# A change to a kernel

A Trainium2 kernel in raw Bass. Each change is traced through the code before it is run; then its result is given, and at the end why.

## The inputs

From the reference program:

~~~python
kernel_name = 'mk_vit_tower_postln_d1_tok_img768_r4_7d75a7'
~~~

The reference program's inputs, by name, type and shape:

~~~text
x: float32 [64, 3, 224, 224]
L0_tok_cls_token: float32 [1, 1, 192]
L0_tok_W: float32 [192, 6912]
L0_tok_b: float32 [192]
L0_attn_W_attn: float32 [192, 576]
L0_attn_b_attn: float32 [576]
L0_attn_W_proj: float32 [192, 192]
L0_attn_b_proj: float32 [192]
L0_ffn_ln1_g: float32 [192]
L0_ffn_ln1_b: float32 [192]
L0_ffn_qkv_w: float32 [576, 192]
L0_ffn_proj_w: float32 [192, 192]
L0_ffn_proj_b: float32 [192]
L0_ffn_ln2_g: float32 [192]
L0_ffn_ln2_b: float32 [192]
L0_ffn_gate_w: float32 [8, 192]
L0_ffn_gate_b: float32 [8]
L0_ffn_w1: float32 [8, 768, 192]
L0_ffn_b1: float32 [8, 768]
L0_ffn_w2: float32 [8, 192, 768]
L0_ffn_b2: float32 [8, 192]
~~~

## The kernel

This version passes the check below. Parts that the changes do not touch are left out, as marked.

~~~python
from contextlib import ExitStack
import numpy as np
import concourse.bass as bass
from concourse import mybir
F32 = mybir.dt.float32
I32 = mybir.dt.int32
ALU = mybir.AluOpType
ACT = mybir.ActivationFunctionType
AX_X = mybir.AxisListType.X
P = 128
BATCH, CHANNELS, SIDE = 64, 3, 224
IMGS = BATCH * CHANNELS
# ... lines 13 to 19 left out
DIM = 192
# ... lines 21 to 29 left out
KH = DIM // 2
# ... lines 31 to 38 left out
EXPERTS, HIDDEN, TOPK = 8, 768, 2
HT = HIDDEN // P
REST = DIM - P
W1_COLS = HIDDEN + HIDDEN // 2 + HT
TT = -(-TOKENS // P)
TPAD = TT * P
TC = 3 * P
NC = TT // 3
# ... lines 47 to 49 left out
def constants():
# ... lines 51 to 94 left out
    return {"dft": dft, "rank_row": np.ascontiguousarray(rank_row), "swaps": swaps, "rank": rank, "causal": causal, "spread": spread, "own_v": own_v, "identity": np.eye(P, dtype=np.float32),
# ... lines 96 to 99 left out
            "before": (n[:, None] < n[None, :]).astype(np.float32), "all_ones": np.ones((P, P), np.float32),
# ... lines 101 to 108 left out
def pipeline(eng, step, first, loops, end):
    for t in range(first):
        step(t, t)
    for start, stop, unroll in loops:
        with eng.Fori(start // unroll, stop // unroll) as body:
            for j in range(unroll):
                step(body * unroll + j, start + j)
        first = stop
    for t in range(first, end):
        step(t, t)
# ... lines 119 to 135 left out
def spectrum(nc, ctx, sem, xh, table, dft_in, power, w_tok, wt, wt_in, load_constants):
    sb = lambda name, shape, dt=F32: ctx.enter_context(nc.sbuf_tensor(name, shape, dt))
# ... lines 138 to 163 left out
    def program_sync(sp):
# ... lines 165 to 177 left out
        all_but_one, last_row = slice(0, FREQ - 1), slice(FREQ - 1, FREQ)
# ... lines 179 to 207 left out
    def program_pool(pool):
        def fold_group(g, j):
            pool.wait_ge(img_in[j % Y_RING], g // Y_RING * 16 + 16)
            at_least(pool, dft1_done, (g - FOLD_RING + 1) * UPG)
            pool.tensor_tensor(fold[:, j % FOLD_RING, 0], img[:, j % Y_RING, 0], img[:, j % Y_RING, 1], ALU.add
                               ).then_inc(fold_done, 1)
        def sum_group(g, j):
            pool.wait_ge(sq_done, UPG * (g + 1))
            at_least(pool, root_done, g - SS_RING + 1)
            for s in range(2):
                last = pool.tensor_tensor(ss[:, j % SS_RING, s], uv[:, j % UV_RING, s, :, 0:FREQ],
                                          uv[:, j % UV_RING, 1 - s, :, FREQ:PAIR], ALU.add)
            last.then_inc(ss_done, UPG)
        def step(t, j):
# ... lines 222 to 226 left out
        pipeline(pool, step, BODY_G, [(BODY_G, GROUPS, BODY_G)], GROUPS + SUM_LAG)
    def program_tensor(pe):
        pe.wait_ge(dft_in_s, 16)
        def first_dft(u, j):
# ... lines 231 to 234 left out
            for i in range(2):
                for chunk in range(2):
                    for part in range(2):
                        x0 = ((j % UPG) * 2 + i) * SIDE + chunk * HALF
                        col = chunk * PAIR + part * FREQ
                        last = pe.matmul(ps1[0:HALF, j % 2, i, col:col + FREQ],
                                         fold[:, j // UPG % FOLD_RING, part, x0:x0 + HALF],
                                         dft[:, part * FREQ:(part + 1) * FREQ], start=True, stop=True)
            last.then_inc(dft1_done, 1)
        def second_dft(u, j):
# ... lines 245 to 249 left out
            for part in range(2):
                last = pe.matmul(out[:, :, part * FREQ:(part + 1) * FREQ], dft[:, FREQ:PAIR],
                                 src[:, 1, :, (1 - part) * FREQ:(2 - part) * FREQ], start=True, stop=True)
            last.then_inc(dft2_done, 1)
        def step(t, j):
# ... lines 255 to 258 left out
        pipeline(pe, step, BODY_U, [(BODY_U, UNITS, BODY_U)], UNITS + S2_LAG)
    def program_scalar(act):
# ... lines 261 to 283 left out
        def step(t, j):
# ... lines 285 to 293 left out
        pipeline(act, step, BODY_U, [(BODY_U, UNITS, BODY_U)], UNITS + RT)
    def program_vector(dve):
        def fold_columns(u, j):
# ... lines 297 to 299 left out
            for part, op in ((0, ALU.add), (1, ALU.subtract)):
                last = dve.tensor_tensor(folded[:, j % A_RING, part], near, far[:, j % 2], op)
            last.then_inc(folded_done, 1)
        def fold_odd(g, j):
            dve.wait_ge(img_in[j % Y_RING], g // Y_RING * 16 + 16)
            at_least(dve, dft1_done, (g - FOLD_RING + 1) * UPG)
            dve.tensor_tensor(fold[:, j % FOLD_RING, 1], img[:, j % Y_RING, 0], img[:, j % Y_RING, 1], ALU.subtract
                              ).then_inc(odd_fold, 1)
        def combine(u, j):
# ... lines 309 to 313 left out
            for part, op in ((0, ALU.subtract), (1, ALU.add)):
                last = dve.tensor_tensor(uv[:, j // UPG % UV_RING, part, i0:i0 + 2, :], even, odd[:, j % 2], op)
            last.then_inc(uv_done, 1)
        ODD = S2_LAG
        def step(t, j):
# ... lines 319 to 325 left out
        pipeline(dve, step, BODY_U, [(BODY_U, UNITS - BODY_U, BODY_U)], UNITS + ODD)
    return program_sync, program_pool, program_tensor, program_scalar, program_vector, stored, root_done
def tokens_of_rings(nc, ctx, sem, rank_row, swaps, index_in, a, table, raw, wt, wt_in, x_all, spare, W, xT, spectrum_done):
    ps = W["psum"]
    sb = lambda name, shape, dt=F32: ctx.enter_context(nc.sbuf_tensor(name, shape, dt))
# ... lines 331 to 361 left out
    def by_pairs(eng, step):
        def pair(q, jq):
            for chunk in range(CHUNKS):
                step(q * CHUNKS + chunk, jq * CHUNKS + chunk, q)
        pipeline(eng, pair, 2, [(2, PAIRS, 2)], PAIRS)
    FINISH_AT, TURN_AT, COPY_AT, PROJECT_AT, K_AT, Q_AT, CLS_TURN_AT = 2, 3, 5, 6, 7, 8, 3
    def program_sync(sp):
        spectrum_done(sp)
        for dst, src in ((ring_pos[:, :, :], a["ring_pos"]), (b_tok[:, :], a["b_tok"].to_broadcast([P, DIM])),
                         (cls[:, :], a["cls"].to_broadcast([BATCH, DIM])),
                         (cls_pos[:, :], a["cls_pos"].to_broadcast([BATCH, DIM]))):
# ... lines 373 to 377 left out
        ones = a["all_ones"].rearrange("(h p) n -> h (p n)", h=2)[:, 0:xT.shape[2]]
# ... lines 379 to 386 left out
    def program_pool(pool):
# ... lines 388 to 396 left out
        def step(n, j):
# ... lines 398 to 409 left out
        for n in range(STEPS):
            step(n, n)
# ... lines 412 to 415 left out
    def program_tensor(pe):
# ... lines 417 to 440 left out
        def step(n, j, pair):
# ... lines 442 to 458 left out
        for n in range(STEPS):
            step(n, n, n // CHUNKS)
        turn(PAIRS, PAIRS)
        busy_work(pe, W, ps[:, 7, :], 1)
        project(PAIRS, PAIRS)
        busy_work(pe, W, ps[:, 7, :], 3)
    def program_scalar(act):
        def batch_copies(b, j):
# ... lines 467 to 472 left out
            part = ps[0:KH, 2, 0:2 * P].rearrange("p (h n) -> p h n", h=2)[:, :, 0:n]
            act.activation(lanes_at(first, count), part.rearrange("p h (s b) -> p h s b", b=BATCH), ACT.Copy)
            at_least(act, batch_mm, b)
            act.activation(batchT[0:KH, j % 2, :, 0:n], part, ACT.Copy).then_inc(batch_set, 1)
        def batch_q(b, j):
# ... lines 478 to 481 left out
            part = ps[0:KH, 3, 0:2 * P].rearrange("p (h n) -> p h n", h=2)[:, :, 0:n]
            act.activation(by_position(q_all, first, count), part.rearrange("p h (s b) -> p h s b", b=BATCH), ACT.Copy
# ... lines 484 to 491 left out
        def step(n, j, pair):
# ... lines 493 to 509 left out
        by_pairs(act, step)
        batch_copies(PAIRS, PAIRS)
        batch_q(PAIRS, PAIRS)
    def program_vector(dve):
# ... lines 514 to 517 left out
        dve.tensor_tensor(cls[:, :], cls[:, :], cls_pos[:, :], ALU.add).then_inc(cls_set, 1)
        dve.tensor_tensor(ring_pos[:, :, :], ring_pos[:, :, :], b_tok[:, None, :].to_broadcast([P, BINS // 2, DIM]),
                          ALU.add).then_inc(adds_set, 1)
        dve.wait_ge(adds_set, 1)
        def finish(q, j):
            dve.wait_ge(points_used, (q + 1) * CHUNKS)
            dve.tensor_tensor(tok[:, bass.ds(q, 1), :], ps[:, j % 2, None, 0:DIM], ring_pos[:, bass.ds(q, 1), :], ALU.add
                              ).then_inc(tok_out, 1)
        def batch_k(b, h):
# ... lines 527 to 530 left out
            part = ps[0:KH, 4, h * P:h * P + n].rearrange("p (s b) -> p s b", b=BATCH)
            dve.tensor_tensor(by_position(k_own[:, h], first, count),
                              part[:, None, :, :].to_broadcast([KH, HPH, count, BATCH]),
                              W["own"][:, :, None, None].to_broadcast([KH, HPH, count, BATCH]), ALU.mult).then_inc(k_out, 1)
        def join_ends(t):
            at_least(dve, patch_stored[t % 2], t // 2 * 16)
            for e in range(2):
                dve.wait_ge(ends_scaled_done, 2 * t + e + 1)
                dve.scalar_tensor_tensor(
# ... lines 540 to 543 left out
                    op0=ALU.mult, op1=ALU.add).then_inc(patch_done, 1)
        def step(n, j, pair):
            if isinstance(n, int) and j == PATCH_AT:
                for t in range(PATCHES):
                    join_ends(t)
            dve.wait_ge(scaled_done, n + 1)
            at_least(dve, points_used, n - SWAPPED + 1)
            for half in range(2):
                kept = rows[:, j % RING, half, :].rearrange("p (d b) -> p d b", b=BATCH)
                other = scaled[:, j % SCALED, half, :].rearrange("p (d b) -> p d b", b=BATCH)
                last = dve.scalar_tensor_tensor(out=points[:, j % SWAPPED].rearrange("p c s h b -> p (c s) h b")[:, :, half, :],
                                                in0=kept, scalar=swaps[:, 1, bass.ds(2 * n + half, 1)], in1=other,
                                                op0=ALU.mult, op1=ALU.add)
            last.then_inc(points_done, 1)
            q, chunk = j // CHUNKS, j % CHUNKS
            if q >= 1 and chunk == FINISH_AT:
                finish(pair - 1, q - 1)
            for h in range(2):
                if chunk == K_AT + h:
                    batch_k(pair, h)
        by_pairs(dve, step)
        finish(PAIRS - 1, PAIRS - 1)
        for h in range(2):
            batch_k(PAIRS, h)
    def done(eng):
        eng.wait_ge(cls_stored, 16)
        eng.wait_ge(tok_stored, 32)
        eng.wait_ge(turned, PAIRS + 1)
    return program_sync, program_pool, program_tensor, program_scalar, program_vector, done, store_tokens
def busy_work(pe, W, bank, count):
    wide = bank.rearrange("p (r n) -> p r n", n=P)
    for _ in range(count):
        pe.matmul(wide, W["identity"], W["all_ones"][:, None, :].to_broadcast([P, 4, P]), start=True, stop=True)
class Chain:
    def __init__(self, eng, sem, per):
        self.eng, self.sem, self.per = eng, sem, per
    def begin(self, item):
        self.base, self.n = item * self.per, 0
    def did(self, ins):
        self.n += 1
        return ins.then_inc(self.sem, 1)
    def wait(self):
        self.eng.wait_ge(self.sem, self.base + self.n)
    def end(self):
        assert self.n == self.per, self.n
def attention_buffers(sb, space):
    sizes = [AUNITS // 2 * UI * DIM, 2 * 2 * DIM, 4 * 2 * HEADS * SEQ, 2 * LANES * P, 2 * 2 * DIM]
    at = [sum(sizes[:n]) for n in range(6)]
    v_half = lambda buf: buf.rearrange("p (u r g e) -> p u r g e", u=AUNITS // 2, g=2, r=LANES)
    return {
        "v_own": [v_half(space[0:HS, at[0]:at[1]]), v_half(sb("v_own", [HS, sizes[0]])[:])],
        "v": space[:, at[1]:at[2]].rearrange("p (r n) -> p r n", r=2),
        "s": space[:, at[2]:at[3]].rearrange("p (r h t) -> p r h t", r=4, t=SEQ),
        "pT": space[0:HS, at[3]:at[4]].rearrange("p (r n) -> p r n", r=2),
        "o": space[:, at[4]:at[5]].rearrange("p (r h d) -> p r h d", r=2, d=HEAD),
# ... lines 599 to 605 left out
def inverse_root(pool, W, var, sem, done_before):
    pool.tensor_scalar(var, var, EPS, None, ALU.add).then_inc(sem, 1)
    pool.wait_ge(sem, done_before + 1)
    pool.tensor_tensor(var, var, W["minus_half"][:, :, None].to_broadcast([P, var.shape[1], 1]), ALU.pow
# ... lines 610 to 612 left out
        last = dve.bn_stats(st[:, t, :], x[:, t, :])
# ... lines 614 to 616 left out
        last = dve.bn_aggr(mv[:, t, :], st[:, t, :])
    last.then_inc(sem, 1)
def normalise(dve, c, x, mv, out, powed, sem):
    dve.wait_ge(powed, 2 * (c + 1))
    for t in range(c * 3, c * 3 + 3):
        last = dve.tensor_scalar(out[:, t, :], x[:, t, :], mv[:, t, 0:1], mv[:, t, 1:2], ALU.subtract, ALU.mult)
    last.then_inc(sem, 1)
def attention(sem, name, W, B, layer, raw, x_all, ready):
    S = lambda n: sem(f"{name}_{n}")
    psum = W["psum"]
# ... lines 627 to 632 left out
    SCORE_BANK, TURN_BANK, VALUE_BANK, V_BANK, BACK_BANK, OWN_BANK = 0, 1, 2, 3, 3, 4
    X_BANK, QK_BANK, OUT_BANK = 4, (6, 7, 1, 2), 4
    raw_in = [S(f"raw_in{c}") for c in range(NC)] if not L1 else None
    x_tr, xT_done, qk_mm, q_act, k_dve = [S(n) if L1 else None for n in ("x_tr", "xT", "qk_mm", "q_act", "k_dve")]
    v_mm, v_out, own_mm, v_done = S("v_mm"), S("v_out"), S("own_mm"), S("v_done")
    t_tr, tT_done, twice = [S(n) if L1 else None for n in ("t_tr", "tT", "twice")]
    stat0, pow0 = [S(n) if not L1 else None for n in ("stat0", "pow0")]
    xin_done = W["xin_done"]
    sc_mm, maxed, less, exped, summed = S("sc"), S("maxed"), S("less"), S("exp"), S("sum")
    p_tr, pT_done, av, o_done, o_tr, oT_done = S("p_tr"), S("pT"), S("av"), S("o"), S("o_tr"), S("oT")
    proj, z_done, stat1, pow1, normed = S("proj"), S("z"), S("stat1"), S("pow1"), S("normed")
    lanes = xT[0:KH].rearrange("p h (b s) -> p h b s", s=LANE)
    def images_of(c):
        first, last = [min(BATCH, n * TC // SEQ) for n in (c, c + 1)]
        return first, BATCH if c == NC - 1 else last
# ... lines 648 to 656 left out
    def qk_complete(eng):
        if L1:
            eng.wait_ge(q_act, NC * 2)
            eng.wait_ge(k_dve, NC * 2)
# ... lines 661 to 677 left out
    def program_sync(sp):
        if not L1:
            ready(sp)
            for c in range(NC):
# ... lines 682 to 684 left out
            sp.dma_start(x_all[0:TAIL, TT - 1, :], raw[SHARE_T * P:TOKENS, :]).then_inc(raw_in[NC - 1], 16)
# ... lines 686 to 689 left out
    def program_pool(pool):
        pool.wait_ge(W["in"], W["in_n"])
        pool.wait_ge(W["fills_set"], 2)
        for c in range(NC if L1 else NC + 1):
            if c < NC:
# ... lines 695 to 699 left out
            if L1:
                pool.wait_ge(z_done, 3 * (c + 1))
                part = slice(c * 3, c * 3 + 3)
                pool.tensor_tensor(x_all[:, part, :], z[:, part, :], x_all[:, part, :], ALU.add).then_inc(twice, 1)
    def program_tensor(pe):
# ... lines 705 to 725 left out
        def project_v(u):
            if L1:
                pe.wait_ge(xT_done, 2 * min(NC, -(-(u + 1) * UT // TC)))
# ... lines 729 to 737 left out
        def own_values(u):
            pe.wait_ge(v_out, u + 1)
            at_least(pe, v_done, u)
            for r in range(LANES):
                lane = slice(r * LANE, r * LANE + SEQ)
# ... lines 743 to 764 left out
        def values(u):
# ... lines 766 to 768 left out
            for g in range(2):
                for h in range(2):
                    for r in range(LANES):
                        at = (g * 2 + h) * P + r * LANE
                        last = pe.matmul(psum[r * LANE:(r + 1) * LANE, VALUE_BANK, (g * 2 + h) * KH:(g * 2 + h + 1) * KH],
# ... lines 774 to 779 left out
            at_least(pe, oT_done, u)
            for n in range(LANES):
                last = pe.transpose(psum[0:KH, BACK_BANK, n * P:(n + 1) * P],
                                    o[:, u % 2, n * HPH:(n + 1) * HPH, :].rearrange("p h d -> p (h d)"), W["identity"])
            last.then_inc(o_tr, 1)
        def out_projection(t):
            if t == 0:
                pe.wait_ge(W["pads_set"], 17)
                pe.wait_ge(v_done, G)
            pe.wait_ge(oT_done, output_units(t))
            at_least(pe, z_done, t - 3)
            for h in range(2):
                last = pe.matmul(psum[:, OUT_BANK + t % 4, 0:DIM], xT[0:KH + h, h, t * P:(t + 1) * P],
                                 W["wp"][0:KH + h, h, :], start=(h == 0), stop=(h == 1))
            last.then_inc(proj, 1)
        def t_transposes(c):
            pe.wait_ge(normed, c + 1)
            at_least(pe, tT_done, 2 * c)
            for h in range(2):
                for i in range(3):
                    last = pe.transpose(psum[0:KH, h, i * P:(i + 1) * P],
                                        W["normed"][:, c * 3 + i, h * KH:(h + 1) * KH], W["identity"])
            last.then_inc(t_tr, 1)
        def router_logits(c):
            pe.wait_ge(tT_done, 2 * (c + 1))
            for t in range(c * 3, c * 3 + 3):
                for h in range(2):
                    last = pe.matmul(psum[:, 2, t * EXPERTS:(t + 1) * EXPERTS], W["tT"][:, h, t * P:(t + 1) * P],
                                     W["gate"][:, h, :], start=(h == 0), stop=(h == 1))
            last.then_inc(W["logits_mm"], 1)
        if L1:
            x_transposes(0)
            x_transposes(1)
            projections(0)
            x_transposes(2)
            projections(1)
            projections(2)
        else:
            pe.wait_ge(W["pads_set"], 17)
            qk_complete(pe)
        by_units([(1, scores), (0, project_v), (1, own_values), (2, p_transposes), (3, values), (4, o_transposes)],
                 out_projection)
        if L1:
            pe.wait_ge(less, G)
            pe.wait_ge(o_done, G)
# ... lines 825 to 830 stand in the diff
    def program_scalar(act):
        act.wait_ge(W["in"], W["in_n"])
        def copy_xT(c):
            for h in range(2):
                act.wait_ge(x_tr, 2 * c + h + 1)
                for at, img, count, pos, n in lane_parts(c):
                    last = act.activation(lanes[:, h, img:img + count, pos:pos + n],
                                          psum[0:KH, X_BANK + h, at:at + count * n].rearrange("p (b s) -> p b s", s=n),
                                          ACT.Identity, scale=W["g1"][:, h:h + 1], bias=W["b1"][:, h:h + 1])
                last.then_inc(xT_done, 1)
        def copy_q(c):
            first, last_img = images_of(c)
            for t in range(2):
                act.wait_ge(qk_mm, c * 4 + t + 1)
                act.activation(q[:, t, first * SEQ:last_img * SEQ], psum[0:KH, QK_BANK[t], 0:(last_img - first) * SEQ], ACT.Copy
                               ).then_inc(q_act, 1)
        def copy_v(u):
            act.wait_ge(v_mm, u + 1)
            at_least(act, own_mm, u - 1)
            act.activation(v[:, u % 2, :], psum[:, V_BANK, 0:2 * DIM], ACT.Copy).then_inc(v_out, 1)
        def exponent(u):
            act.wait_ge(less, u + 1)
            act.activation(s[:, u % 4], s[:, u % 4], ACT.Exp, scale=SCALE).then_inc(exped, 1)
# ... lines 854 to 873 left out
        if L1:
            for c in range(NC):
                act.wait_ge(t_tr, c + 1)
                for h in range(2):
                    act.activation(W["tT"][:, h, c * TC:(c + 1) * TC], psum[0:KH, h, 0:TC], ACT.Identity,
                                   scale=W["g2"][:, h:h + 1], bias=W["b2"][:, h:h + 1]).then_inc(tT_done, 1)
                store_rows(act, c)
    def store_rows(act, c):
        act.wait_ge(normed, c + 1)
        full = min((c + 1) * 3, SHARE_T)
        for to, cols in ((slice(0, DIM), slice(0, DIM)), (slice(DIM, 2 * P), slice(P, DIM))):
            act.dma_start(W["rows_n"][c * TC:full * P, to].rearrange("(t p) e -> p t e", p=P),
                          W["normed"][:, c * 3:full, cols]).then_inc(W["rows_stored"], 16)
            if c == NC - 1:
                act.dma_start(W["rows_n"][SHARE_T * P:TOKENS, to], W["normed"][0:TAIL, SHARE_T, cols]
                              ).then_inc(W["rows_stored"], 16)
    def program_vector(dve):
        dve.wait_ge(W["in"], W["in_n"])
        def place_k(c):
            first, last_img = images_of(c)
            n = (last_img - first) * SEQ
            for h in range(2):
                dve.wait_ge(qk_mm, c * 4 + 3 + h)
                dve.tensor_tensor(k_own[:, h, :, first * SEQ:last_img * SEQ],
                                  psum[0:KH, QK_BANK[2 + h], None, 0:n].to_broadcast([KH, HPH, n]),
                                  W["own"][:, :, None].to_broadcast([KH, HPH, n]), ALU.mult).then_inc(k_dve, 1)
        if L1:
            for c in range(NC):
                place_k(c)
        marks = 1 if L1 else 2
        def mask_and_max(u):
# ... lines 905 to 907 left out
            if not L1:
                dve.tensor_tensor(s[:, u % 4], scores, W["causal"][:, None, :].to_broadcast([P, 2 * HEADS, SEQ]), ALU.add
# ... lines 910 to 914 left out
            dve.tensor_tensor(s[:, u % 4], scores, mx[:, u, :, None].to_broadcast([P, 2 * HEADS, SEQ]), ALU.subtract
                              ).then_inc(less, 1)
        def sums(u):
            dve.wait_ge(exped, u + 1)
            dve.tensor_reduce(rs[:, u, :], s[:, u % 4], AX_X, ALU.add).then_inc(summed, 1)
            dve.wait_ge(summed, 2 * u + 1)
            dve.reciprocal(rs[:, u, :], rs[:, u, :]).then_inc(summed, 1)
        def share_out(u):
            dve.wait_ge(av, u + 1)
            dve.wait_ge(summed, 2 * (u + 1))
            at_least(dve, o_tr, u - 1)
            dve.tensor_tensor(o[:, u % 2], psum[:, VALUE_BANK, 0:2 * DIM].rearrange("p (h d) -> p h d", d=HEAD),
                              rs[:, u, :, None].to_broadcast([P, 2 * HEADS, HEAD]), ALU.mult).then_inc(o_done, 1)
        def place_v(u):
            dve.wait_ge(own_mm, u + 1)
            for r in range(0, LANES, 2):
                last = dve.tensor_tensor(v_own[u // (G // 2)][:, u % (G // 2), r:r + 2],
                                         psum[0:HS, OWN_BANK + r:OWN_BANK + r + 2, 0:2 * DIM].rearrange(
                                             "p r (g e) -> p r g e", g=2),
                                         W["own_v"][:, None, None, :].to_broadcast([HS, 2, 2, DIM]), ALU.mult)
            last.then_inc(v_done, 1)
        by_units([(1, mask_and_max), (2, sums), (1, place_v), (3, share_out)])
        for c in range(NC + 1 if L1 else NC + 2):
            if c < NC:
                if not L1:
                    dve.wait_ge(raw_in[c], 32 if c == NC - 1 else 16)
                for t in range(c * 3, c * 3 + 3):
                    dve.wait_ge(proj, t + 1)
                    dve.tensor_tensor(z[:, t, :], psum[:, OUT_BANK + t % 4, 0:DIM], x_all[:, t, :], ALU.add
# ... lines 944 to 946 left out
            if 1 <= c <= NC:
# ... lines 948 to 953 left out
        dve.wait_ge(normed, NC)
    def done(eng):
        eng.wait_ge(normed, NC)
        if L1:
            eng.wait_ge(tT_done, 2 * NC)
            eng.wait_ge(twice, NC)
    return program_sync, program_pool, program_tensor, program_scalar, program_vector, done
def experts(nc, ctx, sem, W, x_all, rows_n, acc, out, attention_done):
    sb = lambda n, shape, dt=F32: ctx.enter_context(nc.sbuf_tensor(f"moe_{n}", shape, dt))
    S = lambda n: sem(f"moe_{n}")
    w1, normed = W["w1_buf"], W["normed"]
    w2 = W["w2_buf"]
    rowin = sb("rowin", [P, 4, 2 * P])
    rowT = sb("rowT", [P, 2, 2, P])
    w1_now = sb("w1_now", [P, 2, W1_COLS])
    hT = W["z"].rearrange("p t e -> p (t e)")[:, 0:2 * HIDDEN].rearrange("p (r n) -> p r n", r=2)
    y = sb("y", [P, 4, DIM])
    logits = sb("logits", [P, TT, EXPERTS])
    top = sb("top", [P, TT, 8])
    topi = sb("topi", [P, TT, 8], mybir.dt.uint32)
    topf = sb("topf", [P, TT, TOPK])
    e21 = sb("e21", [P, TT])
    den = sb("den", [P, TT])
    share = sb("share", [P, TT, TOPK])
    pick = sb("pick", [P, TOPK, TT, EXPERTS])
# ... lines 979 to 984 stand in the diff
    upto = sb("upto", [P, EXPERTS, EXPERTS])
    end = sb("end", [P, EXPERTS])
    start = sb("start", [P, EXPERTS])
    place = sb("place", [P, TT, EXPERTS])
    picked = sb("picked", [P, TOPK, TT, EXPERTS])
    shared = sb("shared", [P, TOPK, TT, EXPERTS])
    slot_f = sb("slot_f", [P, TOPK, TT])
    slot = sb("slot", [P, TOPK, TT], I32)
    at_i = sb("at_i", [P, 2, TOPK * TT], I32)
    at_f = sb("at_f", [P, 2, TOPK * TT])
    at_lane = W["tT_all"].rearrange("p a n -> p (a n)").rearrange("p (n m) -> p n m", m=P)
    at_tile = sb("at_tile", [P, TOPK * TT, MT])
    sent = sb("sent", [P, TOPK * TT, 2, MT])
    unused = sb("unused", [P, MT])
    source = sb("source", [P, MT], I32)
    target = sb("target", [P, MT], I32)
    slot_share = sb("slot_share", [P, MT])
    past = sb("past", [1, MT, EXPERTS])
    tile_f = sb("tile_f", [1, MT])
    tile_expert = sb("tile_expert", [1, MT], I32)
    st = sb("st", [P, TT, 6])
    mv = sb("mv", [P, TT, 2])
    psum = W["psum"]
    w2_in, route_mm, route, e_done, counted, slot_done = (
        S("w2_in"), S("route_mm"), S("route"), S("e_done"), S("counted"), S("slot"))
    row_in, x_tr, rowT_done, w1_set, h_mm, g_done, y_mm, y_done = (
        [S(f"row_in{i}") for i in range(4)], S("x_tr"), S("rowT"), S("w1_set"), S("h_mm"), S("g_done"),
        S("y_mm"), S("y"))
    marked, found, rows_known, base_stored, added = S("marked"), S("found"), S("rows_known"), S("base_stored"), S("added")
    back_in = [S(f"back_in{c}") for c in range(NC)]
    cw_set, cw_tr, cwT_done, b2_mm, biased = S("cw_set"), S("cw_tr"), S("cwT"), S("b2_mm"), S("biased")
    stat, powed, final, out_done = S("stat"), S("pow"), S("final"), S("out")
    STORED = 16 * (2 * NC + 2)
# ... lines 1018 to 1024 stand in the diff
            for lag, f in parts:
                if not isinstance(n, int) or lag <= n < MT + lag:
                    f(n - lag, (j - lag) % U)
        first = 2 * U
        pipeline(eng, step, first, [(first, MT, U)], MT + lags)
    def expert_of(i, engine):
        return nc.values_load(tile_expert[0:1, bass.ds(i, 1)], engines=[engine], min_val=0, max_val=EXPERTS - 1,
                              skip_runtime_bounds_check_because="the table is clamped to the last expert")
    def program_sync(sp):
        attention_done(sp)
        for e in range(0, EXPERTS, 2):
            sp.dma_start(w2[:, e:e + 2], W["w2"][e * HT:(e + 2) * HT].rearrange("(e m) p n -> p e m n", m=HT)
                         ).then_inc(w2_in, 16)
        def by_chunks(c):
            full = min((c + 1) * 3, SHARE_T)
            return slice(c * TC, full * P), slice(c * 3, full)
        sp.wait_ge(W["fills_set"], 1)
        sp.dma_start(acc[TOKENS:TOKENS + P, :], W["zeros"]).then_inc(base_stored, 16)
        for c in range(NC):
            sp.wait_ge(biased, 3 * (c + 1))
            rows, tiles_of = by_chunks(c)
            sp.dma_start(acc[rows, :].rearrange("(t p) e -> p t e", p=P), x_all[:, tiles_of, :]).then_inc(base_stored, 16)
        sp.dma_start(acc[SHARE_T * P:TOKENS, :], x_all[0:TAIL, SHARE_T, :]).then_inc(base_stored, 16)
        sp.wait_ge(added, 16 * MT)
        for c in range(NC):
            rows, tiles_of = by_chunks(c)
            sp.dma_start(x_all[:, tiles_of, :], acc[rows, :].rearrange("(t p) e -> p t e", p=P)).then_inc(back_in[c], 16)
        sp.dma_start(x_all[0:TAIL, SHARE_T, :], acc[SHARE_T * P:TOKENS, :]).then_inc(back_in[NC - 1], 16)
        flat = out.rearrange("b s e -> (b s) e")
        for c in range(NC):
# ... lines 1055 to 1059 left out
        sp.wait_ge(out_done, 16 * (NC + 1))
    def program_pool(pool):
        pool.wait_ge(W["rows_stored"], STORED)
        pool.wait_ge(rows_known, 1)
        def fetch(i):
            at_least(pool, x_tr, i - 3)
            pool.indirect_dma_start(out=rowin[:, i % 4, :], out_offset=None, in_=rows_n,
                                    in_offset=bass.IndirectOffsetOnAxis(ap=source[:, i, None], axis=0)
                                    ).then_inc(row_in[i % 4], 16)
        def add(i):
            pool.wait_ge(y_done, i + 1)
            if i == 0:
                pool.wait_ge(rows_known, 2)
                pool.wait_ge(base_stored, 16 * (NC + 2))
            else:
                pool.wait_ge(added, 16 * i)
            pool.indirect_dma_start(out=acc, out_offset=bass.IndirectOffsetOnAxis(ap=target[:, i, None], axis=0),
                                    in_=y[:, i % 4, :], in_offset=None, compute_op=ALU.add).then_inc(added, 16)
        for i in range(MT + AHEAD):
            if i < MT:
                fetch(i)
            if i >= AHEAD:
                add(i - AHEAD)
        for c in range(NC):
            pool.wait_ge(stat, 2 * (c + 1))
            inverse_root(pool, W, mv[:, c * 3:c * 3 + 3, 1:2], powed, 2 * c)
# ... lines 1086 to 1099 stand in the diff
            last = pe.transpose(psum[0:EXPERTS, 3 + t // 4, t % 4 * P:(t % 4 + 1) * P], cw[:, t, :], W["identity"])
        last.then_inc(cw_tr, 1)
        pe.wait_ge(cwT_done, 3)
        for t in range(TT):
            pe.matmul(psum[:, BIAS_BANK[t // 2], t % 2 * DIM:(t % 2 + 1) * DIM], cwT[:, t * P:(t + 1) * P], W["b2"],
                      start=True, stop=True).then_inc(b2_mm, 1)
        pe.wait_ge(marked, 3)
        for n in range(TOPK * TT):
# ... lines 1108 to 1113 stand in the diff
        def row_transposes(i, j):
            pe.wait_ge(row_in[j], i // 4 * 16 + 16)
            at_least(pe, rowT_done, 2 * i)
            pe.transpose(psum[:, 0, 0:P], rowin[:, j, 0:P], W["identity"])
            last = pe.transpose(psum[:, 0, P:2 * P], rowin[:, j, P:2 * P], W["identity"])
            last.then_inc(x_tr, 1)
        def hidden(i, j):
            pe.wait_ge(rowT_done, 2 * (i + 1))
            pe.wait_ge(w1_set, i + 1)
            at_least(pe, g_done, 2 * (i - 1))
            def block_of(m):
                return psum[:, 1 + j % 2 * 2 + m % 2, m // 2 * P:(m // 2 + 1) * P]
            for m in range(HT):
                pe.matmul(block_of(m), w1_now[:, j % 2, m * P:(m + 1) * P], rowT[:, j % 2, 0, :], start=(m < 2), stop=False)
            for m in range(HT):
                part = slice(m % 2 * REST, (m % 2 + 1) * REST)
                last = pe.matmul(block_of(m), w1_now[part, j % 2, HIDDEN + m // 2 * P:HIDDEN + (m // 2 + 1) * P],
                                 rowT[part, j % 2, 1, :], start=False, stop=(m >= HT - 2))
                if m >= HT - 2:
                    last.then_inc(h_mm, 1)
        def results(i, j):
            e = expert_of(i, mybir.EngineType.PE)
            pe.wait_ge(g_done, 2 * (i + 1))
            at_least(pe, y_done, i - 1)
            for m in range(HT):
                last = pe.matmul(psum[:, 6 + j % 2, 0:DIM], hT[:, j % 2, m * P:(m + 1) * P],
                                 w2[:, bass.ds(e, 1), m, :].rearrange("p a n -> p (a n)"),
                                 start=(m == 0), stop=(m == HT - 1))
# ... lines 1142 to 1148 stand in the diff
            n = min(4, TT - 4 * b) * P
            act.activation(cwT[:, b * 4 * P:b * 4 * P + n], psum[0:EXPERTS, 3 + b, 0:n], ACT.Copy).then_inc(cwT_done, 1)
        act.activation(e21[:, 0:1], e21[:, 0:1], ACT.Gelu)
        def copy_rowT(i, j):
            act.wait_ge(x_tr, i + 1)
            at_least(act, h_mm, 2 * (i - 1))
            for k in range(2):
                act.activation(rowT[:, j % 2, k, :], psum[:, 0, k * P:(k + 1) * P], ACT.Identity,
                               scale=W["g2_rows"][:, k:k + 1], bias=W["be2_rows"][:, k:k + 1]).then_inc(rowT_done, 1)
        def gelu(i, j):
            at_least(act, y_mm, i - 1)
            act.wait_ge(h_mm, 2 * (i + 1))
            for m in range(HT):
                last = act.activation(hT[:, j % 2, m * P:(m + 1) * P],
                                      psum[:, 1 + j % 2 * 2 + m % 2, m // 2 * P:(m // 2 + 1) * P], ACT.Gelu,
                                      bias=w1_now[:, j % 2, W1_COLS - HT + m, None])
                if m % 3 == 2:
                    last.then_inc(g_done, 1)
        by_tiles(act, [(0, copy_rowT), (1, gelu)])
# ... lines 1168 to 1188 stand in the diff
            last = dve.tensor_tensor(pick[:, k], W["iota"][:, None, 0:EXPERTS].to_broadcast([P, TT, EXPERTS]),
                                     topf[:, :, k, None].to_broadcast([P, TT, EXPERTS]), ALU.is_equal)
        c.did(last)
        c.wait()
        c.did(dve.tensor_tensor(both[:, 0:TT, :], pick[:, 0], pick[:, 1], ALU.add))
# ... lines 1194 to 1199 stand in the diff
        c.did(dve.reciprocal(share[:, :, 0], den[:, :]))
        c.wait()
        c.did(dve.tensor_tensor(share[:, :, 1], e21[:, :], share[:, :, 0], ALU.mult))
        c.wait()
        dve.memset(share[TAIL:P, SHARE_T, :], 0.0).then_inc(share_set, 1)
        dve.wait_ge(share_set, 1)
        for k in range(TOPK):
            dve.tensor_tensor(shared[:, k], pick[:, k], share[:, :, k, None].to_broadcast([P, TT, EXPERTS]),
                              ALU.mult).then_inc(share_set, 1)
        dve.wait_ge(share_set, 1 + TOPK)
        dve.tensor_tensor(cw[:, :, :], shared[:, 0], shared[:, 1], ALU.add).then_inc(cw_set, 1)
        dve.wait_ge(route_mm, 1)
        c.did(dve.tensor_copy(count[:, :], psum[:, 1, TT * EXPERTS:(TT + 1) * EXPERTS]))
        c.wait()
        c.did(dve.tensor_tensor(over[:, :, :], count[:, :, None].to_broadcast([P, EXPERTS, TT]),
                                W["multiples"][:, None, :].to_broadcast([P, EXPERTS, TT]), ALU.is_gt))
        c.wait()
        c.did(dve.tensor_reduce(tiles[:, :], over[:, :, :], AX_X, ALU.add))
        c.wait()
        c.did(dve.tensor_tensor(upto[:, :, :], tiles[:, None, :].to_broadcast([P, EXPERTS, EXPERTS]), W["not_past"],
                                ALU.mult))
        c.wait()
        c.did(dve.tensor_reduce(end[:, :], upto[:, :, :], AX_X, ALU.add))
        c.wait()
        dve.tensor_tensor(start[:, :], end[:, :], tiles[:, :], ALU.subtract).then_inc(sh, 1)
        dve.tensor_tensor(past[:, :, :], end[0:1, None, :].to_broadcast([1, MT, EXPERTS]),
                          W["iota"][0:1, 0:MT, None].to_broadcast([1, MT, EXPERTS]), ALU.is_le).then_inc(sh, 1)
        dve.wait_ge(sh, 2)
        dve.tensor_reduce(tile_f[:, :], past[:, :, :], AX_X, ALU.add).then_inc(sh, 1)
        dve.scalar_tensor_tensor(out=place[:, :, :], in0=start[:, None, :].to_broadcast([P, TT, EXPERTS]),
                                 scalar=float(P), in1=psum[:, 1, 0:TT * EXPERTS].rearrange("p (t e) -> p t e", t=TT),
                                 op0=ALU.mult, op1=ALU.add).then_inc(sh, 1)
        dve.wait_ge(sh, 4)
        dve.tensor_scalar(tile_f[:, :], tile_f[:, :], float(EXPERTS - 1), None, ALU.min).then_inc(sh, 1)
        for k in range(TOPK):
            dve.tensor_tensor(picked[:, k], pick[:, k], place[:, :, :], ALU.mult).then_inc(sh, 1)
        dve.wait_ge(sh, 5 + TOPK)
        dve.tensor_reduce(slot_f[:, :, :], picked[:, :, :, :], AX_X, ALU.add).then_inc(sh, 1)
        dve.wait_ge(sh, 6 + TOPK)
        c.did(dve.tensor_copy(slot[:, :, :], slot_f[:, :, :]))
        c.wait()
        dve.sem_inc(slot_done, 1)
        slots = slot.rearrange("p k t -> p (k t)")
        dve.tensor_scalar(at_i[:, 0, :], slots, P - 1, None, ALU.bitwise_and).then_inc(ah, 1)
        dve.tensor_scalar(at_i[:, 1, :], slots, 7, None, ALU.logical_shift_right).then_inc(ah, 1)
        dve.wait_ge(ah, 2)
        dve.tensor_copy(at_f[:, :, :], at_i[:, :, :]).then_inc(ah, 1)
        dve.wait_ge(ah, 3)
        N = TOPK * TT
        dve.tensor_tensor(at_tile[:, :, :], W["iota"][:, None, 0:MT].to_broadcast([P, N, MT]),
                          at_f[:, 1, :, None].to_broadcast([P, N, MT]), ALU.is_equal).then_inc(ah, 1)
        dve.tensor_tensor(at_lane[:, :, :], W["lanes"][:, None, :].to_broadcast([P, N, P]),
                          at_f[:, 0, :, None].to_broadcast([P, N, P]), ALU.is_equal).then_inc(marked, 1)
        dve.wait_ge(ah, 4)
        dve.wait_ge(share_set, 1)
        tiles_at = at_tile.rearrange("p (k t) m -> p k t m", k=TOPK)
        sent_of = sent.rearrange("p (k t) a m -> p k t a m", k=TOPK)
        for k in range(TOPK):
            last = dve.tensor_tensor(sent_of[:, k, :, 0, :], tiles_at[:, k],
                                     W["token_no"][:, :, None].to_broadcast([P, TT, MT]), ALU.mult)
        last.then_inc(marked, 1)
        for k in range(TOPK):
            last = dve.tensor_tensor(sent_of[:, k, :, 1, :], tiles_at[:, k],
                                     share[:, :, k, None].to_broadcast([P, TT, MT]), ALU.mult)
# ... lines 1264 to 1266 left out
        for t in range(TT):
            dve.wait_ge(b2_mm, min(TT, t // 2 * 2 + 2))
            dve.tensor_tensor(x_all[:, t, :], psum[:, BIAS_BANK[t // 2], t % 2 * DIM:(t % 2 + 1) * DIM], x_all[:, t, :],
                              ALU.add).then_inc(biased, 1)
        dve.wait_ge(found, 1)
        dve.tensor_scalar(source[:, :], psum[:, 2, 0:MT], -1.0, 0.0, ALU.add, ALU.max).then_inc(rows_known, 1)
        dve.tensor_scalar(unused[:, :], psum[:, 2, 0:MT], 0.0, W["spare_row"], ALU.is_equal, ALU.mult).then_inc(ah, 1)
        dve.tensor_copy(slot_share[:, :], psum[:, 2, MT:2 * MT]).then_inc(ah, 1)
        dve.wait_ge(ah, 6)
        dve.scalar_tensor_tensor(out=target[:, :], in0=psum[:, 2, 0:MT], scalar=-1.0, in1=unused[:, :],
                                 op0=ALU.add, op1=ALU.add).then_inc(rows_known, 1)
        dve.wait_ge(slot_done, 2)
        dve.wait_ge(W["w1_in"], 16 * EXPERTS)
        def place_w1(i, j):
            e = expert_of(i, mybir.EngineType.DVE)
            at_least(dve, g_done, 2 * (i - 1))
            dve.tensor_copy(w1_now[:, j % 2, None, :], w1[:, bass.ds(e, 1), :]).then_inc(w1_set, 1)
        def copy_y(i, j):
            dve.wait_ge(y_mm, i + 1)
            at_least(dve, added, 16 * (i - 3))
            dve.tensor_scalar(y[:, j, :], psum[:, 6 + j % 2, 0:DIM], slot_share[:, bass.ds(i, 1)], None, ALU.mult
                              ).then_inc(y_done, 1)
        by_tiles(dve, [(0, place_w1), (2, copy_y)])
        for c in range(NC + 1):
            if c < NC:
                dve.wait_ge(back_in[c], 32 if c == NC - 1 else 16)
# ... lines 1293 to 1299 stand in the diff
          "wqk0", "wv0", "bqk0", "bv0", "wp0", "bp0", "wqk1", "wv1", "wp1", "bp1",
          "g1", "be1", "g2", "be2", "gate", "gate_b", "w1", "w2", "b2", "g2_rows", "be2_rows"]
def build(nc, a, out):
    dram = lambda name, rows, cols: nc.dram_tensor(name, (rows, cols), F32, kind="Internal").ap()
    table = dram("power_table", ROWS, RECORD)
    raw = dram("ring_tokens", TOKENS, DIM)
    rows_n = dram("normed_rows", TOKENS, 2 * P)
    acc = dram("result_rows", TOKENS + P, DIM)
    with ExitStack() as ctx:
        sem = lambda name: ctx.enter_context(nc.semaphore(name))
        rank_row = ctx.enter_context(nc.sbuf_tensor("rank_row", list(a["rank_row"].shape), I32))
        swaps = ctx.enter_context(nc.sbuf_tensor("swaps", list(a["swaps"].shape), F32))
        index_in, wt_in = sem("index_in"), sem("wt_in")
        power = ctx.enter_context(nc.sbuf_tensor("power", [P, R_BUFS, FREQ * 2 * BATCH], F32))
        again = power[:].rearrange("p u n -> p (u n)")
        K_SIZE = HEADS * TOKENS
        W1_SIZE, W2_SIZE = EXPERTS * W1_COLS, EXPERTS * HT * DIM
        WT_SIZE = CHANNELS * 2 * CHUNKS * DIM
        WT_AT = R_BUFS * FREQ * 2 * BATCH - WT_SIZE
        k_own = again[0:KH, 0:K_SIZE].rearrange("p (a h t) -> p a h t", a=2, t=TOKENS)
        wt = again[:, WT_AT:].rearrange("p (c s k e) -> p c s k e", c=CHANNELS, s=2, e=DIM)
        w1_buf = again[:, 0:W1_SIZE].rearrange("p (e n) -> p e n", e=EXPERTS)
        w2_buf = again[:, K_SIZE:K_SIZE + W2_SIZE].rearrange("p (e m n) -> p e m n", e=EXPERTS, m=HT)
        sb = lambda n, shape, dt=F32: ctx.enter_context(nc.sbuf_tensor(n, shape, dt))
        fills_set, pads_set, loaded, w1_in = sem("fills_set"), sem("pads_set"), sem("loaded"), sem("w1_in")
        loads = []
        def constant(name, shape, *, source=None, broadcast=False):
            buf = sb(f"c_{name}", shape)
            src = a[source or name]
            loads.append((buf[:], src.to_broadcast(shape) if broadcast else src))
            return buf[:]
        shared = {}
        for name, shape in (("identity", [P, P]), ("own", [KH, HPH]), ("before", [P, P]), ("all_ones", [P, P]),
# ... lines 1333 to 1349 left out
        moe = dict(gate_b=constant("gate_b", [P, EXPERTS], broadcast=True), b2=constant("b2", [EXPERTS, DIM]),
# ... lines 1351 to 1362 left out
        psum = ctx.enter_context(nc.psum_tensor("psum", [P, 8, 512], F32))
# ... lines 1364 to 1366 left out
        tT_all = sb("tT", [P, 2, TPAD])
        xT, q = sb("xT", [KH + 1, 2, BATCH * LANE]), sb("q", [KH, 2, TPAD])
        shared.update(psum=psum, minus_half=minus_half[:, :], fills_set=fills_set, pads_set=pads_set,
                      tT=tT_all[0:KH], tT_all=tT_all[:], normed=sb("normed", [P, TT, DIM]),
                      z=sb("z", [P, TT, DIM]), xT=xT, q=q, k_own=k_own, q_out=sem("q_out"), k_out=sem("k_out"), logits_mm=sem("logits_mm"),
# ... lines 1372 to 1375 left out
        moe.update(w2=a["w2"], w2_buf=w2_buf, zeros=zeros[:, :])
# ... lines 1377 to 1437 left out
def kernel(**inputs):
# ... lines 1439 to 1449 left out
    arrays = dict(
# ... lines 1451 to 1458 left out
        gate=i["L0_ffn_gate_w"].T, gate_b=i["L0_ffn_gate_b"][None],
# ... lines 1460 to 1472 left out
~~~

## The check

Each version is built for the chip and then run in the instruction-level simulator with its race detector on. The run must end, and the outputs must be finite and agree with the reference within bounds. A version can fail by a data race, a semaphore race, a deadlock, NaN or inf, wrong values, a read of memory that it has not written, or a refusal by the build. The simulator fills memory that was never written with NaN and refuses most reads of bytes that still belong to an earlier tile.

## Change 1, to the kernel above

~~~diff
--- before.py
+++ after.py
@@ -825,6 +825,7 @@
             pe.wait_ge(pT_done, G)
             for c in range(NC + 1):
                 if c < NC:
+                    busy_work(pe, W, psum[:, VALUE_BANK + 1, :], (1, 2, 0)[c])
                     t_transposes(c)
                 if c >= 1:
                     router_logits(c - 1)
@@ -979,6 +980,7 @@
     cw = sb("cw", [P, TT, EXPERTS])
     cwT = sb("cwT", [EXPERTS, TPAD])
     both = sb("both", [P, TT + 1, EXPERTS])
+    earlier = sb("earlier", [P, 2, TT + 1, EXPERTS])
     count = sb("count", [P, EXPERTS])
     over = sb("over", [P, EXPERTS, TT])
     tiles = sb("tiles", [P, EXPERTS])
@@ -1018,7 +1020,8 @@
     AHEAD = 5
     BIAS_BANK = (6, 7, 0, 5, 4)
     U = 4
-    ROUTE_MARKS = 16
+    ROUTE_MARKS = 12
+    LEVELS = 4
     def by_tiles(eng, parts):
         lags = max(lag for lag, _ in parts)
         def step(n, j):
@@ -1086,14 +1089,13 @@
     def program_tensor(pe):
         attention_done(pe)
         pe.wait_ge(W["in"], W["in_n"])
+        busy_work(pe, W, psum[:, 3, :], 2)
         pe.wait_ge(counted, 1)
-        pe.matmul(psum[:, 1, 0:(TT + 1) * EXPERTS], W["before"], both[:, :, :].rearrange("p t e -> p (t e)"),
-                  start=True, stop=False)
-        for ahead in range(TT):
-            later = TT - ahead
-            last = pe.matmul(psum[:, 1, (ahead + 1) * EXPERTS:(TT + 1) * EXPERTS].rearrange("p (t e) -> p t e", t=later),
-                             W["all_ones"], both[:, ahead, None, :].to_broadcast([P, later, EXPERTS]),
-                             start=False, stop=(ahead == TT - 1))
+        counts = psum[:, 1, 0:(TT + 1) * EXPERTS]
+        pe.matmul(counts, W["before"], both[:, :, :].rearrange("p t e -> p (t e)"), start=True, stop=False)
+        pe.wait_ge(summed, LEVELS + 1)
+        last = pe.matmul(counts, W["all_ones"], earlier[:, (LEVELS - 1) % 2].rearrange("p t e -> p (t e)"),
+                         start=False, stop=True)
         last.then_inc(route_mm, 1)
         pe.wait_ge(cw_set, 1)
         for t in range(TT):
@@ -1108,6 +1110,7 @@
             last = pe.matmul(psum[:, 2, 0:2 * MT], at_lane[:, n, :], sent[:, n].rearrange("p a m -> p (a m)"),
                              start=(n == 0), stop=(n == TOPK * TT - 1))
         last.then_inc(found, 1)
+        busy_work(pe, W, psum[:, 3, :], 2)
         pe.wait_ge(biased, TT)
         pe.wait_ge(w2_in, 16 * EXPERTS // 2)
         pe.wait_ge(slot_done, 2)
@@ -1142,7 +1145,7 @@
             last.then_inc(y_mm, 1)
         by_tiles(pe, [(0, row_transposes), (1, hidden), (2, results)])
     def program_scalar(act):
-        act.wait_ge(route, 3)
+        act.wait_ge(apart, 1)
         act.activation(e21[:, :], e21[:, :], ACT.Exp).then_inc(e_done, 1)
         act.wait_ge(cw_tr, 1)
         for b in range(3):
@@ -1168,21 +1171,26 @@
     def program_vector(dve):
         attention_done(dve)
         dve.wait_ge(W["in"], W["in_n"])
+        def top_two(n):
+            part = slice(n * 3, n * 3 + 3)
+            dve.wait_ge(W["logits_mm"], n + 1)
+            dve.tensor_tensor(logits[:, part, :], psum[:, 2, n * 3 * EXPERTS:(n + 1) * 3 * EXPERTS].rearrange(
+                "p (t e) -> p t e", t=3), W["gate_b"][:, None, :].to_broadcast([P, 3, EXPERTS]), ALU.add).then_inc(ranked, 1)
+            dve.wait_ge(ranked, 3 * n + 1)
+            for t in range(n * 3, n * 3 + 3):
+                last = dve.max(top[:, t, :], logits[:, t, :])
+            last.then_inc(ranked, 1)
+            dve.wait_ge(ranked, 3 * n + 2)
+            if n == NC - 1:
+                dve.tensor_tensor(e21[:, :], top[:, :, 1], top[:, :, 0], ALU.subtract).then_inc(apart, 1)
+            for t in range(n * 3, n * 3 + 3):
+                last = dve.max_index(topi[:, t, :], top[:, t, :], logits[:, t, :])
+            last.then_inc(ranked, 1)
+        for n in range(NC):
+            top_two(n)
         c = Chain(dve, route, ROUTE_MARKS)
         c.begin(0)
-        dve.wait_ge(W["logits_mm"], NC)
-        c.did(dve.tensor_tensor(logits[:, :, :], psum[:, 2, 0:TT * EXPERTS].rearrange("p (t e) -> p t e", t=TT),
-                                W["gate_b"][:, None, :].to_broadcast([P, TT, EXPERTS]), ALU.add))
-        c.wait()
-        for t in range(TT):
-            last = dve.max(top[:, t, :], logits[:, t, :])
-        c.did(last)
-        c.wait()
-        c.did(dve.tensor_tensor(e21[:, :], top[:, :, 1], top[:, :, 0], ALU.subtract))
-        for t in range(TT):
-            last = dve.max_index(topi[:, t, :], top[:, t, :], logits[:, t, :])
-        c.did(last)
-        c.wait()
+        dve.wait_ge(ranked, 3 * NC)
         c.did(dve.tensor_copy(topf[:, :, :], topi[:, :, 0:TOPK]))
         c.wait()
         for k in range(TOPK):
@@ -1194,6 +1202,15 @@
         c.wait()
         dve.memset(both[:, TT, :], 0.0)
         dve.memset(both[TAIL:P, SHARE_T, :], 0.0).then_inc(counted, 1)
+        dve.memset(earlier[:, :, 0, :], 0.0)
+        dve.wait_ge(counted, 1)
+        dve.tensor_copy(earlier[:, 1, 1:TT + 1, :], both[:, 0:TT, :]).then_inc(summed, 1)
+        for level in range(LEVELS):
+            step, old, new = 1 << level, earlier[:, (level + 1) % 2], earlier[:, level % 2]
+            dve.wait_ge(summed, level + 1)
+            dve.tensor_copy(new[:, 1:step + 1, :], old[:, 1:step + 1, :])
+            dve.tensor_tensor(new[:, step + 1:, :], old[:, step + 1:, :], old[:, 1:TT + 1 - step, :], ALU.add
+                              ).then_inc(summed, 1)
         dve.wait_ge(e_done, 1)
         c.did(dve.tensor_scalar(den[:, :], e21[:, :], 1.0, None, ALU.add))
         c.wait()
@@ -1293,7 +1310,7 @@
                 statistics(dve, c, x_all, st, mv, stat)
             if c >= 1:
                 normalise(dve, c - 1, x_all, mv, normed, powed, final)
-    sh, ah, share_set = S("sh"), S("ah"), S("share_set")
+    sh, ah, share_set, summed, ranked, apart = S("sh"), S("ah"), S("share_set"), S("summed"), S("ranked"), S("apart")
     return program_sync, program_pool, program_tensor, program_scalar, program_vector
 INPUTS = ["dft", "rank_row", "swaps", "ring_pos", "cls_pos", "causal", "spread", "own_v", "identity", "own", "before", "all_ones", "iota",
           "lanes", "spare_row", "token_no", "multiples", "not_past", "x", "cls", "w_tok", "b_tok",
~~~

### Trace

1. The hunks in order.
- Attention `program_tensor`: adds `busy_work` into bank VALUE_BANK+1 = 3, with counts (1, 2, 0) per chunk.
- `experts` buffers: new `earlier` [P, 2, TT+1, EXPERTS].
- `ROUTE_MARKS` goes 16 to 12, and `LEVELS = 4` is new.
- `experts` PE: `busy_work` on bank 3. The TT accumulating matmuls into bank 1 become one matmul on `earlier`, after `summed` >= 5. A second `busy_work` on bank 3 follows `found`.
- ScalarE: `act.wait_ge(route, 3)` becomes `apart` >= 1.
- VectorE: `top_two(n)` reads bank 2 in thirds. It uses `logits_mm`, `ranked` and `apart`; four `c.did` marks go.
- VectorE: a doubling scan over `earlier`, counting on `summed`.
- Three new semaphores.

2. Sizes. `BIAS_BANK` has five entries indexed by t // 2, and NC = TT // 3. The tuple (1, 2, 0)[c] needs NC <= 3. TT = 9 and NC = 3 fit all of these. `earlier` costs 2*10*8*4 = 640 bytes per partition; the total cannot be formed from the printed lines.

3. Is the scan right? `earlier[:, 1, 1:10]` = `both[:, 0:9]`.
- Level 0: step 1, old half 1, new half 0. It copies entry 1, and `new[2:10] = old[2:10] + old[1:9]`, 8 and 8 entries.
- Level 1: step 2, old half 0, new half 1. It copies 1:3, then 3:10 plus 1:8, 7 and 7.
- Level 2: step 4, new half 0. It copies 1:5, then 5:10 plus 1:6, 5 and 5.
- Level 3: step 8, new half 1. It copies 1:9, then 9:10 plus 1:2, 1 and 1.

Entry t of half 1 holds the sum of `both[0..t-1]`. The PE reads half (LEVELS-1)%2 = 1. The removed loop added `both[ahead]` to columns ahead+1..9, which is the same sum. Slot 0 of both halves is written by the memset, so nothing unwritten is read.

4. Are the scan's steps ordered? `summed` is 1 after the first copy and 2, 3, 4, 5 after the levels. Each level waits `level + 1`, so the previous add is complete before its output is read and before the other half is overwritten. The copy inside a level precedes its add on the strict FIFO, and the add's increment covers it. The memset of slot 0 precedes the first increment. The read of `both` follows `dve.wait_ge(counted, 1)`, which covers both memsets. The PE's `LEVELS + 1` = 5 is reachable, because VectorE waits for nothing from PE in between. No hang here.

5. Bank 1 accumulation. The first matmul has start=True and the second start=False over the same 80 columns, with no other PE matmul between them. VectorE reads bank 1 only after `route_mm`. Operands are [128, 128] and [128, 80] in SBUF, output in PSUM, so they are legal.

6. Does `busy_work` in bank 3 meet a reader? In attention, bank 3 is V_BANK and BACK_BANK. The V copy is behind `v_out`, which `own_values` waits for. The turned-output copy is behind `oT_done`, which `out_projection` waits for; `output_units` is left out. In `experts`, the first call follows `attention_done(pe)`. The second follows `pe.wait_ge(cwT_done, 3)`, so ScalarE's bank 3 read is over. `BIAS_BANK` (6, 7, 0, 5, 4) omits 3. `hidden` later starts its first group there with start=True, on the same engine. Nothing is disturbed.

7. Chain count. The removed `did` calls are logits, max, e21 and max_index, four of them, and 16 - 4 = 12. `end` therefore stays consistent. `apart` rises on the e21 subtraction, made after `ranked` >= 3*2+2 = 8, which covers all nine `max` calls. ScalarE's Exp waits for it. `topf` waits `ranked` >= 9. Each `ranked` value comes from VectorE alone, so no other increment can meet those waits.

8. Now the reads of bank 2 in `top_two`. The writer is `router_logits(c)`: it waits `tT_done` >= 2(c+1), writes `psum[:, 2, t*EXPERTS:...]` for three t, then increments `logits_mm`. PE order is t(0), t(1), r(0), t(2), r(1), r(2). All three chunks share bank 2: columns 0:24, 24:48, 48:72 on all partitions. The old reader waited `logits_mm` >= NC, so the PE was finished with the bank. The new one is `dve.wait_ge(W["logits_mm"], n + 1)`. For n = 0 it needs 1 and reads columns 0:24. Is r(1) or r(2) ordered before that read?

9. Besides the wait on `W["in"]`, the only other gate is `attention_done(dve)`. Its wiring is left out, but the printed layer `done` waits `normed` NC, `tT_done` 2*NC and `twice` NC. None of these follows r(2). Indeed r(2) itself waits `tT_done` >= 6, the same value that frees VectorE. With busy count 0 for c = 2, PE starts r(2) when ScalarE's last copy ends, and VectorE starts `top_two(0)` from the same event once its other waits hold. For n = 1 the wait is 2, also before r(2) ends. Only n = 2 waits for 3. Nothing makes PE wait for VectorE's reads either.

10. Do disjoint columns save it? The Trainium skill's PSUM page says a TensorE write and a VectorE read in the same bank and quadrant at once collide whatever the addresses, and must be guarded by bank. All four quadrants are touched by both sides. The neighbouring code guards by bank: `dve.wait_ge(b2_mm, min(TT, t // 2 * 2 + 2))` waits for both halves before reading one. `gelu` likewise waits for all of `h_mm`. So the suspicion stands: `top_two(0)` and `top_two(1)` read bank 2 while `router_logits(2)` may write it.

11. Later reuse of bank 2 by the `found` matmuls waits `marked` >= 3, well after the logits reads. That is clean.

12. Weighing: scan, chain count, filler matmuls and the Exp handoff hold. The fault is the weakened `logits_mm` wait, a PSUM bank conflict between TensorE writes and VectorE reads. Values would otherwise be correct, since the columns are disjoint. The forecast is a data race report. The remaining doubt is whether the detector judges by bank, and what the left-out `attention_done` wiring adds.

Verdict before the run: it fails with a data race (chance of passing: 24 in 100).

### Result

The version failed with a data race.

~~~text
PsumBankConflict: PSUM bank conflict (core 0): DVE READ(psum) and the earlier PE WRITE(psum) both use PSUM bank 2, partitions 0-31, and nothing orders them: the earlier instruction is PE instruction #2467 and engine DVE is only synchronized with PE instructions through #2455.
Prior Instruction I-3536 :  PE Matmult out=[dt.float32@psum_set+1088:[[4096, 128], [1, 8]]] in=[dt.float32@c_gate_set+8:[[16, 96], [1, 8]], dt.float32@tT_set+2176:[[2304, 96], [1, 128]]] start_tensor_calc=False stop_tensor_calc=True tile_size=(128, 128) tile_position=(0, 0)  update:S[logits_mm]++1
Current Instruction I-7014 : DVE TensorTensor wait:S[logits_mm]>=1 out=[dt.float32@moe_logits_set:[[72, 128], [1, 24]]] in=[dt.float32@psum_set+1024:[[4096, 128], [1, 24]], dt.float32@c_gate_b_set:[[8, 128], [0, 3], [1, 8]]] op=AluOpType.add  update:S[moe_ranked]++1
~~~

## Trying a fix

Steps 8 to 10 found this: DVE I-7014 reads bank 2 after logits_mm >= 1, while PE #2467 (I-3536), column 64, chunk 2, may write; DVE is ordered only through #2455. Each chunk needs its own bank; that keeps the early reads, which waiting for NC would undo.

~~~diff
--- before.py
+++ after.py
@@ -571,4 +571,5 @@
         eng.wait_ge(turned, PAIRS + 1)
     return program_sync, program_pool, program_tensor, program_scalar, program_vector, done, store_tokens
+LOGIT_BANK = (2, 4, 5)
 def busy_work(pe, W, bank, count):
     wide = bank.rearrange("p (r n) -> p r n", n=P)
@@ -805,5 +806,5 @@
             for t in range(c * 3, c * 3 + 3):
                 for h in range(2):
-                    last = pe.matmul(psum[:, 2, t * EXPERTS:(t + 1) * EXPERTS], W["tT"][:, h, t * P:(t + 1) * P],
+                    last = pe.matmul(psum[:, LOGIT_BANK[c], t * EXPERTS:(t + 1) * EXPERTS], W["tT"][:, h, t * P:(t + 1) * P],
                                      W["gate"][:, h, :], start=(h == 0), stop=(h == 1))
             last.then_inc(W["logits_mm"], 1)
@@ -1175,5 +1176,5 @@
             part = slice(n * 3, n * 3 + 3)
             dve.wait_ge(W["logits_mm"], n + 1)
-            dve.tensor_tensor(logits[:, part, :], psum[:, 2, n * 3 * EXPERTS:(n + 1) * 3 * EXPERTS].rearrange(
+            dve.tensor_tensor(logits[:, part, :], psum[:, LOGIT_BANK[n], n * 3 * EXPERTS:(n + 1) * 3 * EXPERTS].rearrange(
                 "p (t e) -> p t e", t=3), W["gate_b"][:, None, :].to_broadcast([P, 3, EXPERTS]), ALU.add).then_inc(ranked, 1)
             dve.wait_ge(ranked, 3 * n + 1)
~~~

Each wait for n + 1 now covers every router write to the bank it guards. Chunks 1 and 2 first write banks 4 and 5 after t_transposes(2) waits normed >= 3, behind the VectorE reads of the projections. Transposes and bias matmuls reuse those banks after cw_set, later than the logits reads. No count or buffer size changes. The remaining risks are a left-out reader of bank 4 or 5 and a second hidden fault. Chance of passing: 86 in 100.

The patched version passed the check.

The run confirms that the check accepts one bank per chunk (not run on a chip). The patch cures the fault: `n + 1` now covers all router writes to the bank read, and the early reads stay, at the price of two more banks. The forecast's order behind the projection reads rests partly on the left-out lines 948 to 953. The hunks were tested only together; the printed lines show no other place to mend.

## Why change 1 failed

The deciding rule stands in the message and in the Trainium skill's PSUM page: two engines need ordering per bank and quadrant, even at disjoint columns. In the original kernel the wait `dve.wait_ge(W["logits_mm"], NC)` protected the bank.

A chip would be harmed if the two overlap: the page gives a collision error, status 1004, and mostly wrong data for the reader.

The trace in hindsight. The forecast before the first run was right. Steps 8 to 10 decided it. Step 9 leaned on the left-out `attention_done` wiring; the message agrees, with synchronization ending 12 PE instructions before the write. Step 10 names only `router_logits(2)` as the writer. The 12 are the six matmuls each of `router_logits(1)` and `router_logits(2)`, so `router_logits(1)` is unordered with `top_two(0)` too. Step 6 rests partly on the left-out `output_units`; the patched version keeps those filler matmuls, and the check accepted them. Both doubts of step 12 are settled: the detector judges by bank, and the wiring orders nothing past #2455. The scan, chain count and `apart` handoff also stand in the patched version.

To carry over. When one wait for a whole PSUM result is split into per-chunk waits, check whether PE still writes later chunks to the same bank and quadrant; disjoint columns do not separate a TensorE write from a VectorE or ScalarE read.
